# Pipeline fill of the fused GNN layer: early node transposes moved to another PSUM tensor, and the Scalar and Vector work of the first steps reordered

A Trainium2 kernel in raw Bass, reviewed for correctness before it was run.

## The reference

~~~python
import numpy as np
import jax
import jax.numpy as jnp
def _softmax(x, axis=-1):
    return jax.nn.softmax(x, axis=axis)
def _gelu(x):
    return jax.nn.gelu(x, approximate=True)
def _silu(x):
    return jax.nn.silu(x)
def _sigmoid(x):
    return jax.nn.sigmoid(x)
def _layernorm(x, axis=-1, eps=1e-05):
    m = jnp.mean(x, axis=axis, keepdims=True)
    v = jnp.var(x, axis=axis, keepdims=True)
    return (x - m) / jnp.sqrt(v + eps)
def _scatter_add(tgt, idx, src, axis=0):
    return tgt.at[idx].add(src)
def _segment_sum(src, seg, n):
    return jax.ops.segment_sum(src, seg, n)
kernel_name = 'mk_gnn_preln_d1_gnn_r32_b36566'
def setup_inputs(seed: int=0):
    np.random.seed(seed)
    _w = jnp.asarray
    def _rec_inputs():
        import jax
        import jax.numpy as jnp
        _gk = jax.random.key(seed)
        x = -0.000202 + 1 * jax.random.normal(jax.random.fold_in(_gk, 1), (50000, 128), jnp.float32)
        src = jax.random.randint(jax.random.fold_in(_gk, 2), (25000,), 0, 50000, jnp.int32)
        dst = jax.random.randint(jax.random.fold_in(_gk, 3), (25000,), 0, 50000, jnp.int32)
        _o = jnp.argsort(dst, stable=True)
        src = src[_o]
        dst = dst[_o]
        edge_attr_32 = 0.000279952 + 1.00013 * jax.random.normal(jax.random.fold_in(_gk, 11), (25000, 32), jnp.float32)
        node_vec = jax.random.uniform(jax.random.fold_in(_gk, 13), (50000,), jnp.float32, 0.0, 0.999884)
        return (x, src, dst, edge_attr_32, node_vec)
    x, src, dst, edge_attr_32, node_vec = _rec_inputs()
    def _L0_gnn_setup():
        import jax, jax.numpy as jnp
        import numpy as np
        N_NODES = 50000
        N_EDGES = 20000
        HIDDEN = 128
        EDGE_DIM = 32
        def _init_linear(key, fan_in, fan_out):
            kw, kb = jax.random.split(key)
            bound = 1.0 / np.sqrt(fan_in)
            W = jax.random.uniform(kw, (fan_in, fan_out), jnp.float32, -bound, bound)
            b = jax.random.uniform(kb, (fan_out,), jnp.float32, -bound, bound)
            return (W, b)
        def _layernorm(x, gamma, beta, eps=1e-05):
            mu = jnp.mean(x, axis=-1, keepdims=True)
            var = jnp.mean(jnp.square(x - mu), axis=-1, keepdims=True)
            return (x - mu) * jax.lax.rsqrt(var + eps) * gamma + beta
        key = jax.random.key(seed)
        ks = jax.random.split(key, 10)
        node_features = jax.random.normal(ks[0], (N_NODES, HIDDEN), jnp.float32)
        edge_index = jax.random.randint(ks[1], (2, N_EDGES), 0, N_NODES, jnp.int64)
        edge_features = jax.random.normal(ks[2], (N_EDGES, EDGE_DIM), jnp.float32)
        coordination = jax.random.uniform(ks[3], (N_NODES,), jnp.float32)
        msg_in = 2 * HIDDEN + EDGE_DIM + 2
        upd_in = 2 * HIDDEN + 1
        mW1, mb1 = _init_linear(ks[4], msg_in, HIDDEN)
        mW2, mb2 = _init_linear(ks[5], HIDDEN, HIDDEN)
        uW1, ub1 = _init_linear(ks[6], upd_in, HIDDEN)
        uW2, ub2 = _init_linear(ks[7], HIDDEN, HIDDEN)
        ln_gamma = jnp.ones((HIDDEN,), jnp.float32)
        ln_beta = jnp.zeros((HIDDEN,), jnp.float32)
        return {'node_features': node_features, 'edge_index': edge_index, 'edge_features': edge_features, 'coordination': coordination, 'mW1': mW1, 'mb1': mb1, 'mW2': mW2, 'mb2': mb2, 'uW1': uW1, 'ub1': ub1, 'uW2': uW2, 'ub2': ub2, 'ln_gamma': ln_gamma, 'ln_beta': ln_beta}
    _L0_gnn_all = _L0_gnn_setup()
    _L0_gnn_in = {k: v for k, v in _L0_gnn_all.items() if k in ('mW1', 'mb1', 'mW2', 'mb2', 'uW1', 'ub1', 'uW2', 'ub2', 'ln_gamma', 'ln_beta')}
    del _L0_gnn_all
    return {'x': x, 'src': src, 'dst': dst, 'edge_attr_32': edge_attr_32, 'node_vec': node_vec, 'L0_gnn_mW1': _L0_gnn_in['mW1'], 'L0_gnn_mb1': _L0_gnn_in['mb1'], 'L0_gnn_mW2': _L0_gnn_in['mW2'], 'L0_gnn_mb2': _L0_gnn_in['mb2'], 'L0_gnn_uW1': _L0_gnn_in['uW1'], 'L0_gnn_ub1': _L0_gnn_in['ub1'], 'L0_gnn_uW2': _L0_gnn_in['uW2'], 'L0_gnn_ub2': _L0_gnn_in['ub2'], 'L0_gnn_ln_gamma': _L0_gnn_in['ln_gamma'], 'L0_gnn_ln_beta': _L0_gnn_in['ln_beta']}
def reference(x, src, dst, edge_attr_32, node_vec, L0_gnn_mW1, L0_gnn_mb1, L0_gnn_mW2, L0_gnn_mb2, L0_gnn_uW1, L0_gnn_ub1, L0_gnn_uW2, L0_gnn_ub2, L0_gnn_ln_gamma, L0_gnn_ln_beta):
    import jax
    import jax.numpy as jnp
    def _L0_gnn_ref(node_features, edge_index, edge_features, coordination, mW1, mb1, mW2, mb2, uW1, ub1, uW2, ub2, ln_gamma, ln_beta):
        import jax, jax.numpy as jnp
        import numpy as np
        N_NODES = 50000
        N_EDGES = 20000
        HIDDEN = 128
        EDGE_DIM = 32
        def _init_linear(key, fan_in, fan_out):
            kw, kb = jax.random.split(key)
            bound = 1.0 / np.sqrt(fan_in)
            W = jax.random.uniform(kw, (fan_in, fan_out), jnp.float32, -bound, bound)
            b = jax.random.uniform(kb, (fan_out,), jnp.float32, -bound, bound)
            return (W, b)
        def _layernorm(x, gamma, beta, eps=1e-05):
            mu = jnp.mean(x, axis=-1, keepdims=True)
            var = jnp.mean(jnp.square(x - mu), axis=-1, keepdims=True)
            return (x - mu) * jax.lax.rsqrt(var + eps) * gamma + beta
        n_nodes = node_features.shape[0]
        src, dst = (edge_index[0], edge_index[1])
        edge_input = jnp.concatenate([node_features[src], node_features[dst], edge_features, coordination[src][:, None], coordination[dst][:, None]], axis=-1)
        h = jax.nn.silu(edge_input @ mW1 + mb1)
        messages = h @ mW2 + mb2
        aggregated = jax.ops.segment_sum(messages, dst, num_segments=n_nodes)
        update_input = jnp.concatenate([node_features, aggregated, coordination[:, None]], axis=-1)
        u = jax.nn.silu(update_input @ uW1 + ub1)
        upd = u @ uW2 + ub2
        return _layernorm(node_features + upd, ln_gamma, ln_beta)
    edge_index = jnp.stack([src, dst])
    h = jnp.maximum(_layernorm(x, axis=-1), 0.0)
    x = x + _L0_gnn_ref(h, edge_index, edge_attr_32, node_vec, L0_gnn_mW1, L0_gnn_mb1, L0_gnn_mW2, L0_gnn_mb2, L0_gnn_uW1, L0_gnn_ub1, L0_gnn_uW2, L0_gnn_ub2, L0_gnn_ln_gamma, L0_gnn_ln_beta)
    return x
_drawn_inputs = setup_inputs
def setup_inputs(seed=0):
    import zlib
    import numpy as np
    out = dict(_drawn_inputs(seed))
    spreads = {'L0_gnn_ln_gamma': (1.0, 0.2), 'L0_gnn_ln_beta': (0.0, 0.1)}
    factors = {'edge_attr_32': 8.0,
     'node_vec': 8.0,
     'L0_gnn_mW1': 5.093,
     'L0_gnn_mb1': 34.836,
     'L0_gnn_mW2': 4.941,
     'L0_gnn_mb2': 51.506,
     'L0_gnn_ub1': 6.929}
    for name, (base, spread) in spreads.items():
        noise = np.random.default_rng([zlib.crc32(name.encode()), seed]).standard_normal(out[name].shape)
        drawn = base * np.exp(spread * noise) if base else spread * noise
        out[name] = jnp.asarray(drawn.astype(out[name].dtype))
    for name, factor in factors.items():
        out[name] = (out[name] * factor).astype(out[name].dtype)
    return out
~~~

## The kernel before

This version passed the check below.

Parts that the change does not touch are left out, as marked.

~~~python
from contextlib import ExitStack
from itertools import count
import concourse.bass as bass
from concourse import mybir
P = 128
H = 128
EDGE_DIM = 32
NODES = 50000
EDGES = 25000
EPS = 1e-5
E_TILES = 4
E_STEP = E_TILES * P
EDGE_STEPS = -(-EDGES // E_STEP)
EDGES_PAD = EDGE_STEPS * E_STEP
EDGE_PAIRS = -(-EDGE_STEPS // 2)
EDGE_COLS = EDGES_PAD // P
N_TILES = 8
N_STEP = N_TILES * P
NODE_STEPS = -(-NODES // N_STEP)
NODES_PAD = NODE_STEPS * N_STEP
NODE_BLOCKS = NODE_STEPS * N_TILES
ROW = H + 1
FEAT = EDGE_DIM + 2
COORDS = 2 * E_TILES
MSG_ROW = H + 1
WINDOW = 112
SEARCH = 256
PER_LANE = 4
LANES = NODE_BLOCKS // PER_LANE
LANE_EDGES = PER_LANE * E_STEP // N_TILES
SEEN = LANE_EDGES + 2 * SEARCH
MSG_ROWS = EDGES_PAD + P
NO_NODE = NODES_PAD + N_STEP
TABLE_STEPS = -(-(NO_NODE + 1 + P) // N_STEP)
TABLE_ROWS = TABLE_STEPS * N_STEP
DUMMY = TABLE_ROWS - P
RING = 4
EARLY_TILES = 3
NODE_LAG = 4
BEFORE_FLAG = 1
MAGIC = 0x5F3759DF
ROOT_SCALE, ROOT_A, ROOT_B = 0.7233932484367724, (-3.0692141, 2.756387), (-0.65370209, 0.8934843)
C_IDENT, C_LOWER = 0, P
C_BOUND = 2 * P
C_SEARCH = C_BOUND + PER_LANE + 1
C_BASE = C_SEARCH + PER_LANE + 1
C_DUMMY = C_BASE + NODE_BLOCKS
C_COLS = C_DUMMY + 1
WHOLE, EDGES_ONLY, NODES_ONLY = "whole", "edges", "nodes"
def wait(eng, semaphore, count):
    if isinstance(count, int) and count <= 0:
        return
    eng.wait_ge(semaphore, count)
def wait_apart(eng, semaphore, count, passed):
    if isinstance(count, int) and count <= 0:
        return
    eng.wait_ge(semaphore, count)
# ... lines 58 to 67 left out
class Iteration:
    def __init__(self, mode, phase, quarter):
        self.mode = mode
        self.phase, self.quarter = phase, quarter
        self.n = RING * quarter + phase
        self.edges, self.nodes = mode != NODES_ONLY, mode != EDGES_ONLY
        self.lag = NODE_LAG if mode == WHOLE else RING
    def _step(self, shift, steps, present):
        n = self.n + shift
        if not present or (isinstance(n, int) and not 0 <= n < steps):
            return None
        return Step(n, self.phase + shift, self.quarter)
    def edge(self, shift):
        return self._step(shift, EDGE_STEPS, self.edges)
    def node(self, shift):
        return self._step(shift - self.lag, NODE_STEPS, self.nodes)
    def edges_upto(self, shift):
        if not self.edges:
            return EDGE_STEPS
        n = self.n + shift + 1
        return min(max(n, 0), EDGE_STEPS) if isinstance(n, int) else n
    def nodes_upto(self, shift):
        if not self.nodes:
            return 0
        n = self.n - self.lag + shift + 1
        return min(max(n, 0), NODE_STEPS) if isinstance(n, int) else n
    def begins_nodes(self):
        return isinstance(self.n, int) and self.n == (BEFORE_FLAG if self.mode == WHOLE else 0)
    def stats_before(self):
        return self.n + (EDGE_STEPS - 1 if self.mode == NODES_ONLY else 0)
PIPELINES = {WHOLE: (11, 47, NODE_STEPS + NODE_LAG + 2),
             EDGES_ONLY: (8, 44, EDGE_STEPS + 3),
             NODES_ONLY: (8, 48, NODE_STEPS + RING + 2)}
def run_pipeline(eng, mode, body, begin=0):
    first, last, total = PIPELINES[mode]
    for n in range(begin, first):
        body(Iteration(mode, n % RING, n // RING))
    with eng.Fori(first // RING, last // RING) as quarter:
        for phase in range(first % RING, first % RING + RING):
            body(Iteration(mode, phase, quarter))
    for n in range(last, total):
        body(Iteration(mode, n % RING, n // RING))
def gnn_layer(nc, rows, x_steps, ends, dst_all, dst_seen, attr, node_vec, mW1, mb1, mW2, mb2, uW1, ub1, uW2, ub2,
              gamma, beta, consts, iota_row, out):
    f32, bf16, i32 = mybir.dt.float32, mybir.dt.bfloat16, mybir.dt.int32
    ALU, ACT, AX = mybir.AluOpType, mybir.ActivationFunctionType, mybir.AxisListType
# ... lines 114 to 118 left out
    msgs = nc.dram_tensor("msgs", (MSG_ROWS, MSG_ROW), f32, kind="Internal").ap()
    msgs_v = msgs[0:EDGES_PAD, :].rearrange("(s p t) f -> s p t f", p=P, t=E_TILES)
    first_dram = nc.dram_tensor("first_dram", (LANES, PER_LANE), i32, kind="Internal").ap()
    table = nc.dram_tensor("table", (TABLE_ROWS, H), f32, kind="Internal").ap()
# ... lines 123 to 125 left out
    with ctx:
        def sb(name, shape, dt=f32):
            return ctx.enter_context(nc.sbuf_tensor(name, shape, dt))
        def pb(name, shape, dt=f32):
            return ctx.enter_context(nc.psum_tensor(name, shape, dt))
        def sem(name):
            return ctx.enter_context(nc.semaphore(name))
        const = sb("const_sb", [P, C_COLS])
        ident, lower = const[:, C_IDENT:C_IDENT + P], const[:, C_LOWER:C_LOWER + P]
        bound = const[0:LANES, C_BOUND:C_BOUND + PER_LANE + 1]
        search_from = const[0:LANES, C_SEARCH:C_SEARCH + PER_LANE + 1]
        dummy_row = const[:, C_DUMMY:C_DUMMY + 1]
        w_src, w_dst, w_feat = sb("w_src", [P, H]), sb("w_dst", [P, H]), sb("w_feat", [P, H])
        w_node, w_agg, w_msg, w_msg_t = sb("w_node", [P, H]), sb("w_agg", [P, H]), sb("w_msg", [P, H]), sb("w_msg_t", [P, H])
# ... lines 140 to 146 left out
        gamma_row, beta_row = sb("gamma_row", [P, 1, H]), sb("beta_row", [P, 1, H])
        b2_col, b2_cols, node_bias = sb("b2_col", [P, 1]), sb("b2_cols", [P, P]), sb("node_bias", [P, 1])
        seen, ones = sb("seen", [LANES, SEEN], i32), sb("ones", [LANES, 2 * SEARCH])
        is_below, below = sb("is_below", [LANES, PER_LANE + 1, 2 * SEARCH]), sb("below", [LANES, PER_LANE + 1])
# ... lines 151 to 157 left out
        ends_norm = [sb(f"ends_norm{b}", [P, 2 * E_TILES, H]) for b in range(2)]
        ends_t = sb("ends_t", [P, 2 * E_STEP])
        coords = [sb(f"coords{b}", [COORDS, P]) for b in range(RING)]
        feat_t = [sb(f"feat_t{b}", [P, 2, E_STEP]) for b in range(RING // 2)]
        hidden_e = sb("hidden_e", [P, E_STEP])
        msg = [sb(f"msg{b}", [P, E_TILES, MSG_ROW]) for b in range(RING)]
        x_in = [sb(f"x_in{b}", [P, N_TILES, H]) for b in range(RING)]
        x_beta = [sb(f"x_beta{b}", [P, N_TILES, H]) for b in range(RING)]
        x_norm = [sb(f"x_norm{b}", [P, N_TILES, H]) for b in range(2)]
        h_t = [sb(f"h_t{b}", [P, N_STEP]) for b in range(2)]
        msg_in = [sb(f"msg_in{b}", [P, N_TILES, MSG_ROW]) for b in range(2)]
        iota = sb("iota_sb", [P, N_TILES, P])
# ... lines 170 to 173 left out
        NS = 3 * N_TILES
# ... lines 175 to 231 left out
        N_FOLD, N_WEIGHTS, N_LATE = 6, 5, 2
# ... lines 233 to 246 left out
        def _(sp):
# ... lines 248 to 356 left out
            sp.dma_start(seen[:, :], dst_seen).then_inc(seen_loaded, 16)
            sp.dma_start(const[:, :], consts).then_inc(consts_loaded, 16)
            sp.wait_ge(zeros_made, 1)
            sp.dma_start(msgs[EDGES_PAD:MSG_ROWS, :], zeros[:, 0:2, :].rearrange("p a b -> p (a b)")[:, 0:MSG_ROW]).then_inc(tail_cleared, 16)
# ... lines 361 to 373 left out
        def _(pool):
# ... lines 375 to 398 left out
            run_steps(pool, body, scatter)
        @block.tensor
        def _(pe):
            def cols(t):
                return slice(t * P, (t + 1) * P)
            pe.wait_ge(consts_loaded, 16)
            pe.wait_ge(worst_ready, 1)
            nc.tensor.transpose(ps_t[0:1, E_STEP:E_STEP + P], worst[:, :], ident).then_inc(worst_turned, 1)
            pe.wait_ge(fold_loaded, 16 * N_FOLD)
            nc.tensor.transpose(ps_t[:, 0:P], w_msg[:, :], ident).then_inc(weights_multiplied, 1)
            pe.wait_ge(biases_spread, 1)
            nc.tensor.matmul(ps_hid[:, E_STEP:E_STEP + P], mb2_cols[:, :], w_agg[:, :], start=True, stop=True)
            nc.tensor.matmul(ps_upd[:, 0:P], w_node[:, :], b2_cols[:, :], start=True, stop=True)
            pe.wait_ge(weights_copied, 1)
            nc.tensor.matmul(ps_hid[:, 0:P], w_msg_t[:, :], w_agg[:, :], start=True, stop=True).then_inc(weights_multiplied, 1)
            pe.wait_ge(weights_copied, 2)
            pe.wait_ge(node_bias_ready, 1)
            pe.wait_ge(weights_loaded, 16 * N_WEIGHTS)
            def keep_busy(products):
                for _ in range(products):
                    nc.tensor.matmul(ps_upd[:, 0:E_STEP], ident, const[:, 0:E_STEP], start=True, stop=True)
            keep_busy(2)
            def body(it):
                near, k, own, e = it.node(1), it.node(0), it.edge(-1), it.edge(-2)
                def begin_messages():
                    if not e:
                        return
                    pe.wait_ge(ends_copied, e.n + 1)
                    wait(pe, msg_ready, e.n)
                    nc.tensor.matmul(ps_e[:, :], w_src[:, :], ends_t[:, 0:E_STEP], start=True, stop=False)
                    nc.tensor.matmul(ps_e[:, :], w_dst[:, :], ends_t[:, E_STEP:], start=False, stop=False)
                    pe.wait_ge(attr_loaded[e.slot // 2], (e.fills4 + 1) * 16)
                    pe.wait_ge(coords_moved[e.slot], (e.fills4 + 1) * 32)
                    nc.tensor.matmul(ps_e[:, :], w_feat[:, :], feat_t[e.slot // 2][:, e.slot % 2, :], start=False, stop=True).then_inc(hidden_e_summed, 1)
                def turn_coords():
                    if not own:
                        return
                    pe.wait_ge(gathered[own.slot], (own.fills4 + 1) * 32 * E_TILES)
                    wait(pe, coords_copied, own.n)
                    nc.tensor.transpose(ps_f[0:COORDS, 0:P], ends_in[own.slot][:, :, :, H].rearrange("p s t -> p (s t)"), ident).then_inc(coords_turned, 1)
                def turn_nodes(edges_copied):
                    if not near:
                        return
                    pe.wait_ge(x_norm_ready, near.n + 1)
                    wait(pe, x_copied, near.n)
                    wait(pe, ends_copied, edges_copied)
                    for j in range(N_TILES):
                        last = nc.tensor.transpose(ps_t[:, cols(j)], x_norm[near.half][:, j, :], ident)
                    last.then_inc(x_transposed, 1)
                def end_messages():
                    if not e:
                        return
                    pe.wait_ge(hidden_e_ready, e.n + 1)
                    if isinstance(e.n, int) and e.n == 0:
                        pe.wait_ge(bias_split, 1)
                    nc.tensor.matmul(ps_e[:, :], ones_bf[:, :], bias_rows[:, :, :].rearrange("p t h -> p (t h)"), start=True, stop=False)
                    for t in range(E_TILES):
                        last = nc.tensor.matmul(ps_e[:, cols(t)], hidden_e[:, cols(t)], w_fold[:, :], start=False, stop=t == E_TILES - 1)
                    last.then_inc(msg_summed, 1)
                def turn_ends(nodes_copied):
                    if not own:
                        return
                    pe.wait_ge(ends_norm_ready, own.n + 1)
                    wait(pe, ends_copied, own.n)
                    wait(pe, x_copied, nodes_copied)
                    for t in range(2 * E_TILES):
                        last = nc.tensor.transpose(ps_t[:, cols(t)], ends_norm[own.half][:, t, :], ident)
                    last.then_inc(ends_transposed, 1)
                if not k:
                    begin_messages()
                    turn_coords()
                    end_messages()
                    early = it.mode != NODES_ONLY and isinstance(it.n, int) and BEFORE_FLAG <= it.n < NODE_LAG
                    if early:
                        keep_busy((5, 2, 4)[it.n - BEFORE_FLAG])
                    turn_ends(it.nodes_upto(0))
                    if early:
                        keep_busy(1)
                    turn_nodes(it.edges_upto(-1))
                    return
                begin_messages()
                turn_coords()
                turn_nodes(it.edges_upto(-2))
                end_messages()
                pe.wait_ge(x_copied, k.n + 1)
                pe.wait_ge(coord_loaded[k.half], 16 * (k.fills2 + 1))
                if isinstance(k.n, int) and k.n == 0:
                    pe.wait_ge(coord_rows_loaded, 32)
                if it.mode == NODES_ONLY:
                    pe.wait_ge(agg_loaded[k.half], 16 * (k.fills2 + 1))
                for half in range(2):
                    tiles = range(half * E_TILES, (half + 1) * E_TILES)
                    bank = slice(half * E_STEP, (half + 1) * E_STEP)
                    wait(pe, hidden_n_ready, 2 * k.n - 1 + half)
                    nc.tensor.matmul(ps_hid[:, bank], w_node[:, :], h_t[k.half][:, bank], start=True, stop=False)
                    pe.wait_ge(match_ready, 2 * k.n + 1 + half)
                    for j in tiles:
                        last = nc.tensor.matmul(ps_hid[:, cols(j)], msg_in[k.half][0:WINDOW + 1, j, 0:H], match[k.half][0:WINDOW + 1, j, :],
                                                start=False, stop=j == tiles[-1] and it.mode == WHOLE)
                        if it.mode == NODES_ONLY:
                            last = nc.tensor.matmul(ps_hid[:, cols(j)], agg_in[k.half][:, j, :], ident, is_transpose=True,
                                                    start=False, stop=j == tiles[-1])
                    last.then_inc(hidden_n_summed, 1)
                turn_ends(it.nodes_upto(1))
                for half in range(2):
                    wait(pe, centred_ready, 2 * k.n - 1 + half)
                    pe.wait_ge(hidden_n_ready, 2 * k.n + 1 + half)
                    tiles = range(half * E_TILES, (half + 1) * E_TILES)
                    for j in tiles:
                        nc.tensor.matmul(ps_upd[:, cols(j)], hidden_n[:, cols(j)], w_out[:, :], start=j == tiles[0], stop=False)
                    for j in tiles:
                        last = nc.tensor.matmul(ps_upd[:, cols(j)], h_t[k.half][:, cols(j)], ident, is_transpose=True,
                                                start=False, stop=j == tiles[-1])
                    last.then_inc(update_summed, 1)
            def scatter():
                with pe.Fori(0, EDGE_COLS) as i:
                    pe.wait_ge(lone_equal_ready, i + 1)
                    pe.wait_ge(lone_sums_ready, i)
                    nc.tensor.matmul(ps_f[:, 0:P], lone_equal[:, :], lone_msg[:, 0:H], start=True, stop=True).then_inc(lone_summed, 1)
            run_steps(pe, body, scatter)
        @block.scalar
        def _(act):
            for dst, source in (
                    (w_msg[:, :], mW2), (w_agg[:, :], uW1[H:2 * H, :]), (w_node[:, :], uW1[0:H, :]),
                    (mb2_col[:, :], mb2.rearrange("(p o) -> p o", o=1)),
                    (b2_col[:, :], ub2.rearrange("(p o) -> p o", o=1)),
                    (ub1_col[:, :], ub1.rearrange("(p o) -> p o", o=1))):
                act.dma_start(dst, source).then_inc(fold_loaded, 16)
# ... lines 527 to 538 left out
            act.wait_ge(weights_multiplied, 1)
            nc.scalar.activation(w_msg_t[:, :], ps_t[:, 0:P], ACT.Copy).then_inc(weights_copied, 1)
            act.wait_ge(weights_multiplied, 2)
            nc.scalar.activation(w_fold[:, :], ps_hid[:, 0:P], ACT.Copy)
            nc.scalar.activation(fold_bias[:, 0, :], ps_hid[:, E_STEP:E_STEP + P], ACT.Copy).then_inc(weights_copied, 1)
            act.wait_ge(node_bias_ready, 1)
            act.wait_ge(weights_loaded, 16 * N_WEIGHTS)
            def body(it):
                later, near, k, own, e = it.node(2), it.node(1), it.node(0), it.edge(-1), it.edge(-2)
                further, done = it.node(5), it.node(-2)
                was = (it.phase - 1) % RING
# ... lines 550 to 555 left out
                def store_nodes():
# ... lines 557 to 559 left out
                    act.dma_start(out_v[done.n], y_out[done.half][:, :, :]).then_inc(stored[done.half], 16)
                def norm(dst, source, c, function=ACT.Identity):
                    return nc.scalar.activation(dst, source, function, bias=minus[was][:, c:c + 1], scale=rstd[was][:, c:c + 1])
                def activate_edges():
                    if not e:
                        return
                    act.wait_ge(hidden_e_summed, e.n + 1)
                    wait(act, msg_summed, e.n)
                    nc.scalar.activation(hidden_e[:, :], ps_e[:, :], ACT.Silu, bias=mb1_col[:, :]).then_inc(hidden_e_ready, 1)
                def copy_coords():
                    if not own:
                        return
                    act.wait_ge(coords_turned, own.n + 1)
                    wait(act, hidden_e_summed, own.n - RING + 1)
                    nc.scalar.activation(coords[own.slot][:, :], ps_f[0:COORDS, 0:P], ACT.Copy).then_inc(coords_copied, 1)
                def copy_nodes():
                    if not near:
                        return
                    act.wait_ge(x_transposed, near.n + 1)
                    wait(act, update_summed, 2 * near.n - 2)
                    nc.scalar.activation(h_t[near.half][:, :], ps_t[:, :], ACT.Identity, bias=b2_col[:, :]).then_inc(x_copied, 1)
                def evict_messages():
                    if not e:
                        return
                    act.wait_ge(msg_summed, e.n + 1)
                    wait(act, msg_stored[e.slot], 16 * e.fills4)
                    nc.scalar.activation(msg[e.slot][:, :, 0:H], ps_e[:, :].rearrange("p (t h) -> p t h", t=E_TILES), ACT.Copy).then_inc(msg_ready, 1)
                def norm_ends(tiles):
                    if not own:
                        return
                    if tiles.start == 0:
                        begin_ends()
                    for c in tiles:
                        last = norm(ends_norm[own.half][:, c, :], ends_in[own.slot][:, c // E_TILES, c % E_TILES, 0:H], c)
                    if tiles.stop == 2 * E_TILES:
                        last.then_inc(ends_norm_ready, 1)
                def begin_ends():
                    act.wait_ge(edge_loaded[own.slot // 2], (own.fills4 + 1) * 16)
                    wait(act, msg_stored[own.slot], 16 * own.fills4)
                    nc.scalar.activation(msg[own.slot][:, :, H:H + 1], end_idx[own.slot // 2][:, own.slot % 2, :, 1:2], ACT.Copy).then_inc(dst_copied, 1)
                    act.wait_ge(rstd_ready, 2 * it.stats_before())
                    act.wait_ge(gathered[own.slot], (own.fills4 + 1) * 32 * E_TILES)
                    wait(act, ends_transposed, own.n - 1)
                def copy_ends():
                    if not own:
                        return
                    act.wait_ge(ends_transposed, own.n + 1)
                    wait(act, hidden_e_summed, own.n)
                    nc.scalar.activation(ends_t[:, :], ps_t[:, :], ACT.Relu).then_inc(ends_copied, 1)
                def norm_nodes():
                    if not later:
                        return
                    act.wait_ge(rstd_ready, 2 * it.stats_before())
                    act.wait_ge(x_loaded[later.slot], 16 * (later.fills4 + 1))
                    wait(act, x_transposed, later.n - 1)
                    for j in range(N_TILES):
                        last = norm(x_norm[later.half][:, j, :], x_in[later.slot][:, j, :], 2 * E_TILES + j, ACT.Relu)
                    last.then_inc(x_norm_ready, 1)
                if not k:
                    activate_edges()
                    copy_coords()
                    if e and isinstance(e.n, int) and e.n == 0:
                        norm_ends(range(2 * E_TILES))
                        evict_messages()
                    else:
                        evict_messages()
                        norm_ends(range(2 * E_TILES))
                    copy_ends()
                    copy_nodes()
                    norm_nodes()
                    if it.node(-1):
                        store_nodes()
                    return
                norm_ends(range(EARLY_TILES))
                activate_edges()
                copy_coords()
                copy_nodes()
                evict_messages()
                norm_ends(range(EARLY_TILES, 2 * E_TILES))
                for half in range(2):
                    bank = slice(half * E_STEP, (half + 1) * E_STEP)
                    act.wait_ge(hidden_n_summed, 2 * k.n + 1 + half)
                    wait(act, update_summed, 2 * k.n - 1 + half)
                    nc.scalar.activation(hidden_n[:, bank], ps_hid[:, bank], ACT.Silu, bias=node_bias[:, :]).then_inc(hidden_n_ready, 1)
                    if half == 0:
                        store_nodes()
                copy_ends()
                load_nodes()
                norm_nodes()
            run_steps(act, body)
        STAT_OPS = 7
        MEAN, SQUARES = 1, 2
        BIAS_AT = 32
        HALF = N_TILES // 2
        X_AT = 2 * E_TILES
        Y_AT = X_AT + N_TILES
        @block.vector
        def _(dve):
            V = nc.vector
# ... lines 659 to 691 left out
            V.tensor_copy(mb2_cols[:, :], mb2_col[:, :].broadcast_to([P, P]))
            V.tensor_copy(b2_cols[:, :], b2_col[:, :].broadcast_to([P, P])).then_inc(biases_spread, 1)
            dve.wait_ge(worst_turned, 1)
            V.tensor_reduce(worst_all[:, :], ps_t[0:1, E_STEP:E_STEP + P], AX.X, ALU.max).then_inc(search_ops, 1)
            dve.wait_ge(search_ops, 8)
            V.tensor_scalar(sorted_near[:, :], worst_all[:, :], 0.0, None, ALU.is_le).then_inc(flag_known, 1)
            dve.wait_ge(weights_multiplied, 2)
            V.tensor_tensor(node_bias[:, :], ub1_col[:, :], ps_upd[:, 0:1], ALU.subtract).then_inc(node_bias_ready, 1)
            dve.wait_ge(weights_copied, 2)
            def split_bias():
# ... lines 702 to 719 left out
            def body(it):
# ... lines 721 to 726 left out
                def centre(j):
                    if not prev:
                        return
                    if j == 0:
                        dve.wait_ge(y_stats, prev.n + 1)
                        wait(dve, out_ready, prev.n)
                        if isinstance(prev.n, int) and prev.n == 0:
                            dve.wait_ge(late_loaded, 16 * N_LATE)
# ... lines 735 to 738 left out
                def match_nodes(half):
# ... lines 740 to 743 left out
                    if half == 0:
                        wait(dve, hidden_n_summed, 2 * k.n - 2)
                        if isinstance(k.n, int) and k.n == 0:
                            dve.wait_ge(iota_loaded, 16)
                    tiles = slice(half * HALF, (half + 1) * HALF)
                    V.scalar_tensor_tensor(match[k.half][0:WINDOW, tiles, :], iota[0:WINDOW, tiles, :],
                                           const[0:WINDOW, bass.ds(C_BASE + N_TILES * k.n, 1)],
                                           msg_in[k.half][0:WINDOW, tiles, H:H + 1].broadcast_to([WINDOW, HALF, P]),
                                           ALU.add, ALU.is_equal).then_inc(match_ready, 1)
                def finish(j):
                    if not done:
                        return
                    if j == 0:
                        dve.wait_ge(centred_ready, 2 * done.n + 2)
                        dve.wait_ge(rstd_ready, 2 * it.stats_before())
                        dve.wait_ge(x_beta_ready, done.n + 1)
                        wait(dve, stored[done.half], 16 * done.fills2)
                    last = V.scalar_tensor_tensor(y_out[done.half][:, j, :], centred[:, j, :], rstd[was][:, Y_AT + j:Y_AT + j + 1],
                                                  x_beta[done.slot][:, j, :], ALU.mult, ALU.add)
                    if j == HALF - 1 and isinstance(done.n, int) and done.n == NODE_STEPS - 1:
                        last.then_inc(half_out, 1)
                    if j == N_TILES - 1:
                        last.then_inc(out_ready, 1)
                def add_beta(half):
                    if not later:
                        return
                    if half == 0:
                        if k:
                            dve.wait_ge(x_loaded[later.slot], 16 * (later.fills4 + 1))
                        wait(dve, out_ready, later.n - RING + 1)
                        if isinstance(later.n, int) and later.n == 0:
                            dve.wait_ge(late_loaded, 16 * N_LATE)
                    tiles = slice(half * HALF, (half + 1) * HALF)
                    last = V.tensor_tensor(x_beta[later.slot][:, tiles, :], x_in[later.slot][:, tiles, :],
                                           beta_row[:, :, :].broadcast_to([P, HALF, H]), ALU.add)
                    if half == 1:
                        last.then_inc(x_beta_ready, 1)
                def x_stat(n, j, into):
                    if not n:
                        return
# ... lines 784 to 788 left out
                def y_stat(j):
                    if not prev:
                        return
                    if j % HALF == 0:
                        dve.wait_ge(update_summed, 2 * prev.n + 1 + j // HALF)
                    last = pair_stats(own_stats, Y_AT + j, ps_upd[:, j * P:(j + 2) * P].rearrange("p (t f) -> p t f", f=H))
                    if j == N_TILES - 2:
                        last.then_inc(y_stats, 1)
                late = prev and not new and not ahead
                def between(j):
                    if late:
                        centre(j)
                        centre(j + 1)
                    elif k:
                        x_stat(ahead, j, next_stats)
                if late:
                    match_nodes(0)
                    match_nodes(1)
                    for j in range(N_TILES):
                        finish(j)
                    for j in range(0, N_TILES, 2):
                        y_stat(j)
                else:
                    for j in range(0, N_TILES, 2):
                        y_stat(j)
                        finish(j)
                        finish(j + 1)
                    match_nodes(0)
                    match_nodes(1)
                    for j in range(N_TILES):
                        centre(j)
                if nxt and it.begins_nodes():
                    for j in range(0, N_TILES, 2):
                        x_stat(nxt, j, own_stats)
                if new:
                    dve.wait_ge(gathered[new.slot], (new.fills4 + 1) * 32 * E_TILES)
                    for c in range(0, 2 * E_TILES, 2):
                        side, t = divmod(c, E_TILES)
                        last = pair_stats(own_stats, c, ends_in[new.slot][:, side, t:t + 2, 0:H])
                    last.then_inc(ends_stats, 1)
                if not (new or nxt or prev):
                    for j in range(0, N_TILES, 2):
                        x_stat(ahead, j, next_stats)
                    add_beta(0)
                    add_beta(1)
                    return
                base = it.stats_before() * STAT_OPS
                lo = 0 if new else X_AT if nxt else Y_AT
                hi = Y_AT + N_TILES if prev else Y_AT if nxt else X_AT
                at = slice(lo, hi)
                if new:
                    dve.wait_ge(ends_stats, new.n + 1)
                if nxt:
                    dve.wait_ge(x_stats, nxt.n + 1)
                wait(dve, rstd_ready, 2 * it.stats_before())
                if late:
                    dve.wait_ge(y_stats, prev.n + 1)
                V.tensor_scalar(var[:, at], own_stats[:, at, SQUARES], 1.0 / H, EPS, ALU.mult, ALU.add).then_inc(stat_ops, 1)
                between(0)
                dve.wait_ge(stat_ops, base + 1)
# ... lines 849 to 856 left out
                dve.wait_ge(stat_ops, base + 4)
                V.scalar_tensor_tensor(root_p[:, at], root_e[:, at], ROOT_A[0], root_e[:, at], ALU.add, ALU.mult).then_inc(stat_ops, 1)
                V.scalar_tensor_tensor(root_q[:, at], root_e[:, at], ROOT_B[0], root_e[:, at], ALU.add, ALU.mult).then_inc(stat_ops, 1)
                dve.wait_ge(stat_ops, base + 5)
                V.scalar_tensor_tensor(root_r[:, at], root_p[:, at], ROOT_A[1], guess[:, at], ALU.add, ALU.mult).then_inc(stat_ops, 1)
                if k:
                    add_beta(0)
                dve.wait_ge(stat_ops, base + 7)
                wait(dve, ends_norm_ready, it.edges_upto(-RING))
                wait(dve, x_norm_ready, it.nodes_upto(-1))
                V.scalar_tensor_tensor(rstd[b][:, at], root_q[:, at], ROOT_B[1], root_r[:, at], ALU.add, ALU.mult).then_inc(rstd_ready, 1)
                if k:
                    add_beta(1)
                dve.wait_ge(rstd_ready, 2 * it.stats_before() + 1)
                V.scalar_tensor_tensor(minus[b][:, at], own_stats[:, at, MEAN], -1.0, rstd[b][:, at], ALU.mult, ALU.mult).then_inc(rstd_ready, 1)
                if not k:
                    add_beta(0)
                    add_beta(1)
                if not (k or late):
                    for j in range(0, N_TILES, 2):
                        x_stat(ahead, j, next_stats)
            def scatter():
                V.memset(msg_in[0][0:WINDOW, :, :], 0.0)
                V.memset(msg_in[1][0:WINDOW, :, :], 0.0).then_inc(no_messages, 1)
                with dve.Fori(0, EDGE_COLS) as i:
                    dve.wait_ge(lone_loaded, 48 * i + 48)
                    V.scalar_tensor_tensor(lone_equal[:, :], lone_dst[:, :], lone_own[:, 0:1], lower, ALU.is_equal, ALU.mult,
                                           accum_out=lone_upto[:, 0:1]).then_inc(lone_equal_ready, 1)
                    dve.wait_ge(lone_equal_ready, i + 1)
                    V.tensor_scalar(lone_repeats[:, :], lone_upto[:, :], -1.0, float(DUMMY + P), ALU.add, ALU.mult).then_inc(lone_repeats_ready, 1)
                    dve.wait_ge(lone_repeats_ready, i + 1)
                    V.scalar_tensor_tensor(lone_row[:, :], lone_repeats[:, :], dummy_row, lone_own[:, :], ALU.min, ALU.max).then_inc(lone_row_ready, 1)
                    dve.wait_ge(lone_summed, i + 1)
                    V.tensor_copy(lone_sums[:, :], ps_f[:, 0:P]).then_inc(lone_sums_ready, 1)
                dve.wait_ge(no_messages, 1)
            run_steps(dve, body, scatter, split_bias)
def kernel(x, src, dst, edge_attr_32, node_vec, L0_gnn_mW1, L0_gnn_mb1, L0_gnn_mW2, L0_gnn_mb2, L0_gnn_uW1,
# ... lines 894 to 905 left out
    x_steps = x_pad.reshape(NODE_STEPS, N_TILES, P, H).transpose(0, 2, 1, 3).reshape(NODE_STEPS * P, N_TILES * H)
    ends = np.full((2 * EDGE_PAIRS * E_STEP, 2), NODES, src.dtype)
    ends[:EDGES, 0] = src
    ends[:EDGES, 1] = dst
# ... lines 910 to 915 left out
    dst_seen = np.stack([dst_wide[p * LANE_EDGES:p * LANE_EDGES + SEEN] for p in range(LANES)])
    attr_pad = np.zeros((2 * EDGE_PAIRS * E_STEP, EDGE_DIM), attr.dtype)
    attr_pad[:EDGES] = attr
    attr_pad = attr_pad.reshape(EDGE_PAIRS, 2, P, E_TILES, EDGE_DIM).transpose(0, 4, 1, 3, 2).reshape(EDGE_PAIRS * EDGE_DIM, 2 * E_STEP)
    lanes, blocks = np.arange(P), np.arange(NODE_BLOCKS)
    consts = np.zeros((P, C_COLS), np.float32)
    consts[:, C_IDENT:C_IDENT + P] = np.eye(P)
    consts[:, C_LOWER:C_LOWER + P] = np.tri(P)
    near = lanes[:, None] * PER_LANE + np.arange(PER_LANE + 1)
    consts[:, C_BOUND:C_SEARCH] = near * P
    consts[:, C_SEARCH:C_BASE] = near * (LANE_EDGES // PER_LANE) - SEARCH
    consts[:, C_BASE:C_DUMMY] = blocks * P
    consts[:, C_DUMMY] = DUMMY + lanes
# ... lines 929 to 934 left out
    args = [nc.dram_tensor(n, a.shape, mybir.dt.from_np(a.dtype), kind="ExternalInput").ap() for n, a in arrays.items()]
    out = nc.dram_tensor("out", (NODE_STEPS * P, N_TILES * H), mybir.dt.float32, kind="ExternalOutput").ap()
# ... lines 937 to 941 left out
~~~

## The change

The change shortens the fill of the whole-pipeline mode. At the last step before node work begins, the first node block is transposed into the still idle `ps_upd` instead of `ps_t`, so it need not wait for the edge transposes to be copied out, and the warm-up products move to `ps_hid`. The Scalar engine copies nodes before ends, and on the first node step it normalises ends only after the edge activations. The Vector engine does the look-ahead node statistics and the beta addition before it waits for gathered ends.

~~~diff
--- before.py
+++ after.py
@@ -92,8 +92,10 @@
         n = self.n - self.lag + shift + 1
         return min(max(n, 0), NODE_STEPS) if isinstance(n, int) else n
     def begins_nodes(self):
         return isinstance(self.n, int) and self.n == (BEFORE_FLAG if self.mode == WHOLE else 0)
+    def turns_first(self):
+        return self.mode == WHOLE and isinstance(self.n, int) and self.n == NODE_LAG - 1
     def stats_before(self):
         return self.n + (EDGE_STEPS - 1 if self.mode == NODES_ONLY else 0)
 PIPELINES = {WHOLE: (11, 47, NODE_STEPS + NODE_LAG + 2),
              EDGES_ONLY: (8, 44, EDGE_STEPS + 3),
@@ -415,9 +417,9 @@
             pe.wait_ge(node_bias_ready, 1)
             pe.wait_ge(weights_loaded, 16 * N_WEIGHTS)
             def keep_busy(products):
                 for _ in range(products):
-                    nc.tensor.matmul(ps_upd[:, 0:E_STEP], ident, const[:, 0:E_STEP], start=True, stop=True)
+                    nc.tensor.matmul(ps_hid[:, 0:E_STEP], ident, const[:, 0:E_STEP], start=True, stop=True)
             keep_busy(2)
             def body(it):
                 near, k, own, e = it.node(1), it.node(0), it.edge(-1), it.edge(-2)
                 def begin_messages():
@@ -440,11 +442,13 @@
                     if not near:
                         return
                     pe.wait_ge(x_norm_ready, near.n + 1)
                     wait(pe, x_copied, near.n)
-                    wait(pe, ends_copied, edges_copied)
+                    if not it.turns_first():
+                        wait(pe, ends_copied, edges_copied)
+                    turned = ps_upd if it.turns_first() else ps_t
                     for j in range(N_TILES):
-                        last = nc.tensor.transpose(ps_t[:, cols(j)], x_norm[near.half][:, j, :], ident)
+                        last = nc.tensor.transpose(turned[:, cols(j)], x_norm[near.half][:, j, :], ident)
                     last.then_inc(x_transposed, 1)
                 def end_messages():
                     if not e:
                         return
@@ -467,15 +471,18 @@
                 if not k:
                     begin_messages()
                     turn_coords()
                     end_messages()
+                    if it.turns_first():
+                        turn_nodes(0)
                     early = it.mode != NODES_ONLY and isinstance(it.n, int) and BEFORE_FLAG <= it.n < NODE_LAG
                     if early:
-                        keep_busy((5, 2, 4)[it.n - BEFORE_FLAG])
+                        keep_busy((5, 2, 2)[it.n - BEFORE_FLAG])
                     turn_ends(it.nodes_upto(0))
                     if early:
                         keep_busy(1)
-                    turn_nodes(it.edges_upto(-1))
+                    if not it.turns_first():
+                        turn_nodes(it.edges_upto(-1))
                     return
                 begin_messages()
                 turn_coords()
                 turn_nodes(it.edges_upto(-2))
@@ -576,9 +583,10 @@
                     if not near:
                         return
                     act.wait_ge(x_transposed, near.n + 1)
                     wait(act, update_summed, 2 * near.n - 2)
-                    nc.scalar.activation(h_t[near.half][:, :], ps_t[:, :], ACT.Identity, bias=b2_col[:, :]).then_inc(x_copied, 1)
+                    turned = ps_upd if it.turns_first() else ps_t
+                    nc.scalar.activation(h_t[near.half][:, :], turned[:, :], ACT.Identity, bias=b2_col[:, :]).then_inc(x_copied, 1)
                 def evict_messages():
                     if not e:
                         return
                     act.wait_ge(msg_summed, e.n + 1)
@@ -623,20 +631,22 @@
                         evict_messages()
                     else:
                         evict_messages()
                         norm_ends(range(2 * E_TILES))
+                    copy_nodes()
                     copy_ends()
-                    copy_nodes()
                     norm_nodes()
                     if it.node(-1):
                         store_nodes()
                     return
-                norm_ends(range(EARLY_TILES))
+                early = 0 if isinstance(k.n, int) and k.n == 0 else EARLY_TILES
+                if early:
+                    norm_ends(range(early))
                 activate_edges()
                 copy_coords()
                 copy_nodes()
                 evict_messages()
-                norm_ends(range(EARLY_TILES, 2 * E_TILES))
+                norm_ends(range(early, 2 * E_TILES))
                 for half in range(2):
                     bank = slice(half * E_STEP, (half + 1) * E_STEP)
                     act.wait_ge(hidden_n_summed, 2 * k.n + 1 + half)
                     wait(act, update_summed, 2 * k.n - 1 + half)
@@ -819,19 +829,20 @@
                         centre(j)
                 if nxt and it.begins_nodes():
                     for j in range(0, N_TILES, 2):
                         x_stat(nxt, j, own_stats)
+                if not k:
+                    for j in range(0, N_TILES, 2):
+                        x_stat(ahead, j, next_stats)
+                    add_beta(0)
+                    add_beta(1)
                 if new:
                     dve.wait_ge(gathered[new.slot], (new.fills4 + 1) * 32 * E_TILES)
                     for c in range(0, 2 * E_TILES, 2):
                         side, t = divmod(c, E_TILES)
                         last = pair_stats(own_stats, c, ends_in[new.slot][:, side, t:t + 2, 0:H])
                     last.then_inc(ends_stats, 1)
                 if not (new or nxt or prev):
-                    for j in range(0, N_TILES, 2):
-                        x_stat(ahead, j, next_stats)
-                    add_beta(0)
-                    add_beta(1)
                     return
                 base = it.stats_before() * STAT_OPS
                 lo = 0 if new else X_AT if nxt else Y_AT
                 hi = Y_AT + N_TILES if prev else Y_AT if nxt else X_AT
@@ -868,14 +879,8 @@
                 if k:
                     add_beta(1)
                 dve.wait_ge(rstd_ready, 2 * it.stats_before() + 1)
                 V.scalar_tensor_tensor(minus[b][:, at], own_stats[:, at, MEAN], -1.0, rstd[b][:, at], ALU.mult, ALU.mult).then_inc(rstd_ready, 1)
-                if not k:
-                    add_beta(0)
-                    add_beta(1)
-                if not (k or late):
-                    for j in range(0, N_TILES, 2):
-                        x_stat(ahead, j, next_stats)
             def scatter():
                 V.memset(msg_in[0][0:WINDOW, :, :], 0.0)
                 V.memset(msg_in[1][0:WINDOW, :, :], 0.0).then_inc(no_messages, 1)
                 with dve.Fori(0, EDGE_COLS) as i:
~~~

## The check

The check is the build for the chip, then a run in the instruction-level simulator with its race detector on. The run must end, and the outputs must be finite and agree with the reference within bounds. The ways it can end:

A. it passes
B. a data race: two accesses to the same memory (SBUF, PSUM or DRAM) that nothing orders, a PSUM bank conflict among them
C. a semaphore race: a wait that different increments can meet, or an increment or clear that is not ordered with a wait and can change what the wait sees
D. deadlock or hang: instructions wait on each other for ever, whether the build finds the cycle, the simulator stops, or the run times out
E. NaN or inf turns up in an output or on the way
F. wrong values: finite, but they differ from the reference by more than the check allows
G. a read of memory that was never written or still holds another tile's data, or an access out of bounds
H. the build refuses the kernel: no space, an operand or instruction that the hardware rules do not allow, or a check of the builder such as low-precision accumulation
I. the chip stops the program with an error

## The review, before the run

`turns_first()` holds only for WHOLE at n = 3. There near = node 0, k is None, own = edge 2 and e = edge 1.

**`ps_upd`.**
- The setup product in `ps_upd[:, 0:P]` is read by Vector for `node_bias`. PE waits `node_bias_ready` before the body.
- At n = 3 PE writes all eight tiles and ACT reads them after `x_transposed` >= 1. PE and ACT choose `turned` by the same predicate.
- The next PE write is at n = 4, after `pe.wait_ge(x_copied, k.n + 1)` = 1.
- Vector first reads it at n = 5, after `update_summed`. Safe, also per bank.

**`ps_hid`.** Setup results are read by ACT before `weights_copied` reaches 2, and PE waits for 2 before `keep_busy(2)`. Nobody reads the warm-up products. Node 0 begins with `start=True`. Safe.

**`ps_t`.** At n = 3 only `turn_ends` uses it, and it waits `ends_copied` >= 2. At n = 4 `turn_nodes` waits `ends_copied` >= `edges_upto(-2)` = 3, and `turn_ends` waits `x_copied` >= 2. Safe.

**Order of ACT against PE at n = 3.**
- `turn_nodes(0)` needs `x_norm_ready` >= 1, which comes from the end of ACT's n = 2.
- PE has already passed `hidden_e_ready` >= 2, which comes later in ACT's program.
- ACT's `copy_nodes` before `copy_ends` therefore matches PE.
- No other no-k step has both a near node and an own edge: NODES_ONLY has no edges, and near is None at WHOLE n = 53 and 54. No cycle.

**ACT at k.n = 0.** `norm_ends(range(0, 8))` meets both `tiles.start == 0` and `tiles.stop == 2 * E_TILES`, so there is one `begin_ends` and one increment. In the loop k.n is symbolic, so `early` stays 3.

**Vector coverage.** Each `x_stat(ahead)` and `add_beta` still runs once. With `late`, `ahead` is None. At n = 54 `new`, `nxt`, `prev`, `ahead` and `later` are None and the step returns. `x_stats` reaches 2 at n = 1 before the wait for 1, but both increments come from one in-order engine. The existing `stat_ops` wait for base + 5, with op 6 already issued, relies on the same order.

**`add_beta` without its own load wait.** At n = 2 and n = 3 it takes nodes 0 and 1. Their `x_loaded` was already awaited by `x_stat` at n = 1. `late_loaded` is now awaited before edge 2's statistics. This hangs only if those loads depend on those statistics, which is unlikely; the issuing lines are not shown.

**Least trusted: `x_stat(ahead, j, next_stats)` in the no-k steps.**
- In every step that computes statistics, it used to run after `wait(dve, rstd_ready, 2 * it.stats_before())`. It now runs before it.
- Suppose the statistics alternate between two buffers. Then at n = 2 `next_stats` is the buffer whose columns 0:16 the `minus[b]` operation of n = 1 reads through `own_stats[:, at, MEAN]`. `x_stat` rewrites columns 8:16.
- Between the two, Vector probably waits only for `x_loaded`. The n = 1 wait for `2 * stats_before + 1` covers `rstd`, not `minus`. The same happens at n = 3.
- This is a write after a read on one engine. In-order execution gives the right values.
- The Trainium skill's VectorE page reports stale data only for same-engine read-after-write.
- However, the kernel guards same-engine write-after-read elsewhere: `wait(dve, out_ready, prev.n)` for `centred`, and the `out_ready` wait in `add_beta`. The detector may demand such a guard.
- With four statistics buffers there is no overlap. The declaration is not shown, so this suspicion stays open.

**Numerics, shapes and dtypes.** The transposes and the copy are unchanged apart from the PSUM tensor. `ps_upd` is indexed over the same eight 128-column tiles as `ps_t`.

Chances: A 0.56, B 0.30, C 0.02, D 0.05, E 0.01, F 0.02, G 0.02, H 0.01, I 0.01.

Forecast: A.

## The result

The version failed with a data race.

~~~text
RaceCondition: Single-core race (core 0)
WRITE(stats1) without proper synchronization with prior op READ(stats1) which is DVE instruction #77, but this WRITE is only synchronized with DVE instructions through #76.
Prior Instruction I-7472 : DVE TensorScalarPtr wait:S[rstd_ready]>=3 out=[dt.float32@minus1_set:[[24, 128], [1, 16]]] in=[dt.float32@stats1_set+1:[[72, 128], [3, 16]], -1, dt.float32@rstd1_set:[[24, 128], [1, 16]]] op0=AluOpType.mult reverse0=False op1=AluOpType.mult reverse1=False apply_transpose=False is_tensor_scalar_addr=False is_scalar_tensor_tensor=True is_tensor_tensor_scan=False negate_second_output=False  update:S[rstd_ready]++1
Current Instruction I-7474 : DVE BNStats wait:S[x_loaded2]>=16 out=[dt.float32@stats1_set+24:[[72, 128], [1, 6]]] in=[dt.float32@x_in2_set:[[1024, 128], [1, 128], [128, 2]]] 
~~~

## The repair

A later version passed the same check. Against the failing version:

~~~diff
--- before.py
+++ after.py
@@ -825,18 +825,20 @@
                         finish(j + 1)
                     match_nodes(0)
                     match_nodes(1)
                     for j in range(N_TILES):
                         centre(j)
                 if nxt and it.begins_nodes():
                     for j in range(0, N_TILES, 2):
                         x_stat(nxt, j, own_stats)
                 if not k:
+                    if ahead:
+                        wait(dve, rstd_ready, 2 * it.stats_before())
                     for j in range(0, N_TILES, 2):
                         x_stat(ahead, j, next_stats)
                     add_beta(0)
                     add_beta(1)
                 if new:
                     dve.wait_ge(gathered[new.slot], (new.fills4 + 1) * 32 * E_TILES)
                     for c in range(0, 2 * E_TILES, 2):
                         side, t = divmod(c, E_TILES)
                         last = pair_stats(own_stats, c, ends_in[new.slot][:, side, t:t + 2, 0:H])
~~~

## Why

The fault is the new place of the look-ahead statistics in the Vector body. The failing version runs `x_stat(ahead, j, next_stats)` under `if not k:`, ahead of the step's own `wait(dve, rstd_ready, 2 * it.stats_before())`. Before the change, in every step that computes statistics, those calls stood after that wait.

**The read.** Instruction I-7472 waits `S[rstd_ready]>=3` and writes `minus1`. It comes from `V.scalar_tensor_tensor(minus[b][:, at], own_stats[:, at, MEAN], -1.0, ...)`, which stands behind `dve.wait_ge(rstd_ready, 2 * it.stats_before() + 1)`. Three means `stats_before()` is 1, so this is step n = 1. It reads offset 1 with stride 3 for 16 columns of `stats1`, that is the mean of columns 0 to 15.

**The write.** After `minus`, step 1 issues no more Vector work in the new order. At n = 2 there is no `prev`, `done` or `k`, and `begins_nodes()` is false. The first Vector operation is therefore `x_stat(ahead, 0, next_stats)`. I-7474 is that operation: it reads `x_in2`, waits `x_loaded2` >= 16, and writes 6 values at `stats1_set+24`. Offset 24 is column 8, which is `X_AT`, so it covers columns 8 and 9. Offsets 25 and 28 are means that I-7472 reads. `stats1` is thus `own_stats` at n = 1 and `next_stats` at n = 2.

**What orders them.** I-7474 waits only for a load. The latest Vector result already waited for is `rstd_ready` = 3, which I-7472 itself awaited. It comes from the `rstd[b]` operation just before it, which fits "only synchronized with DVE instructions through #76". The increment of I-7472 brings `rstd_ready` to 4. The wait for 4 is the step-2 wait, which now comes after the write. The detector does not accept program order on one engine as an order between the two.

In the passing version the same write to `stats1` came at the end of step 2, after `rstd_ready` >= 4. Steps with `k` keep that order, since `between(j)` follows the wait.

**The repair.** The added `wait(dve, rstd_ready, 2 * it.stats_before())` removes the fault. At n = 2 it asks for 4, the count that I-7472 signals on completion, so the write starts after the read has finished. At n = 3 it asks for 6, which covers the same pattern on the other buffer; the failing run stopped before that step, so a report there is not run. This is a real order, not a way of hiding the access. Where the step goes on to compute statistics, the same wait comes later anyway, so the step as a whole gains no new dependency. `if ahead:` limits the wait to steps that issue look-ahead statistics.

The rest of the change has nothing to do with this message: `turns_first`, the use of `ps_upd` and `ps_hid`, the new order of `copy_nodes` and `copy_ends`, `early` on the Scalar engine, and the earlier `add_beta` calls. The repair leaves all of them as they were, and the later version passed.

The lines that declare the statistics buffers are not printed. The message shows that step 2 writes the buffer step 1 reads, as with two alternating buffers. Whether the failing version would have given right values is not run.

## On a chip

Nothing shown settles whether a chip would be harmed. The Trainium skill's page "PSUM — Partial Sum Buffer" calls the Vector queue strict FIFO, and its page "VectorE: DVE Perf Modes" reports measured stale data for read-after-write without a semaphore, but gives no measurement for a write after a read in a later instruction. Harm looks unlikely here, because the 16-element read is issued ahead of the overwriting statistics operation, but that is an inference.

## The review in hindsight

The review named the cause and chose another letter. It singled out `x_stat(ahead, j, next_stats)`, said "It now runs before it" of the `rstd_ready` wait, and gave the right pair: the `minus[b]` read of n = 1 against the write of columns 8:16 at n = 2. It also saw that the n = 1 wait "covers `rstd`, not `minus`".

The step that went wrong was the weighing: "In-order execution gives the right values." That answers whether the values are right, while the check also runs a race detector. The review had already cited the line that pointed the other way. In `centre`, `wait(dve, out_ready, prev.n)` makes Vector wait for Vector's own `finish` to have read `centred` before it is overwritten. That is a same-engine guard for a write after a read, so the passing kernel already treated program order as not enough.

Two facts were open: whether the statistics buffers alternate by two, and which waits `x_stat` itself holds. The lines that show them are not printed, so leaving them open was fair. The wait that the moved code had lost asks for exactly the count that the previous step's `minus` brings, which was a reason to lean towards B.

## What to carry to other kernels

When work moves earlier within one engine's program, list every wait it used to stand behind and ask which buffer reuse each wait was ordering. This race detector wants a wait or an explicit drain for a write after a read even when both are on the Vector engine; program order did not satisfy it. Here the wait for 3 covered the operation that signalled 3 but not the reader after it, which signals 4, so check whether the count awaited includes the increment of the last reader or of a later compute instruction on its engine.
